# A change to a kernel

A Trainium2 kernel in raw Bass. Each change is traced through the code before it is run; then its result is given, and at the end why.

## The inputs

From the reference program:

~~~python
kernel_name = 'mk_cond_resid_d4_seqx_r4_0da226'
~~~

The reference program's inputs, by name, type and shape:

~~~text
x: float32 [2, 1024, 256]
cond_64: float32 [2, 64]
fside_16xSxS_0: float32 [16, 1024, 1024]
mask_BxS_bf1: bool [2, 1024]
mask_BxS_bk0: bool [2, 1024]
L0_cond_g_norm: float32 [256]
L0_cond_Wq: float32 [256, 1024]
L0_cond_Wkv: float32 [256, 128]
L0_cond_q_scale: float32 [64]
L0_cond_k_scale: float32 [64]
L0_cond_null_attn_bias: float32 [16]
L0_cond_w0: float32 [1, 256]
L0_cond_b0: float32 [256]
L0_cond_g0: float32 [256]
L0_cond_w1: float32 [256, 256]
L0_cond_b1: float32 [256]
L0_cond_g1: float32 [256]
L0_cond_w2: float32 [256, 16]
L0_cond_b2: float32 [16]
L0_cond_Wout: float32 [1024, 256]
L0_cond_g_out: float32 [256]
L1_cond_g_in: float32 [256]
L1_cond_null_attn_bias: float32 [16]
L1_cond_Wq: float32 [256, 1024]
L1_cond_Wkv: float32 [256, 128]
L1_cond_Wo: float32 [1024, 256]
L1_cond_g_out: float32 [256]
L2_cond_wt: float32 [8, 256]
L2_cond_wg: float32 [8, 64]
L2_cond_w_gate: float32 [8, 256, 128]
L2_cond_w_up: float32 [8, 256, 128]
L2_cond_w_down: float32 [8, 128, 256]
L2_cond_sw_gate: float32 [256, 256]
L2_cond_sw_up: float32 [256, 256]
L2_cond_sw_down: float32 [256, 256]
L3_cond_wt: float32 [8, 256]
L3_cond_wg: float32 [8, 64]
L3_cond_w_gate: float32 [8, 256, 128]
L3_cond_w_up: float32 [8, 256, 128]
L3_cond_w_down: float32 [8, 128, 256]
L3_cond_sw_gate: float32 [256, 256]
L3_cond_sw_up: float32 [256, 256]
L3_cond_sw_down: float32 [256, 256]
~~~

## The kernel

This version passes the check below. Parts that the changes do not touch are left out, as marked.

~~~python
import concourse.bass as bass
from concourse import mybir
from contextlib import ExitStack
F32 = mybir.dt.float32
F16 = mybir.dt.float16
I32 = mybir.dt.int32
U8 = mybir.dt.uint8
ALU = mybir.AluOpType
ACT = mybir.ActivationFunctionType
AX = mybir.AxisListType.X
P = 128
B, S, D = 2, 1024, 256
H, DH = 16, 64
INNER = H * DH
TILES = S // P
KC = D // P
HU = 4
HG = H // HU
UNITS = HG * B
STEPS = 2 * TILES
UW = HU * DH
E, M = 8, 128
# ... lines 23 to 27 left out
WS = 256.0
# ... lines 29 to 32 left out
class Plan:
    def __init__(self):
        self.steps = STEPS * UNITS * HU
        self.groups = []
# ... lines 37 to 43 left out
    def tile(self, n):
        return (n // (UNITS * HU)) % TILES
# ... lines 46 to 51 left out
    def at(self, n):
        return list(self.of(n)) if 0 <= n < self.steps else []
    def groups_done(self, n):
        return self.first_group[n + 1]
def model(nc, a, out):
    plan = Plan()
    N = plan.steps
    ctx = ExitStack()
    with ctx:
# ... lines 61 to 70 left out
        wq = [sb(f"wq{i}", [P, 2, KC, INNER], F16) for i in range(2)]
        wkv = [sb(f"wkv{i}", [P, 2, KC, 2 * DH], F16) for i in range(2)]
        wo = [sb(f"wo{i}", [P, 2, INNER // P, D], F16) for i in range(2)]
# ... lines 74 to 77 left out
        q_a = sb("q_a", [P, 2, HU * P], F16)
        q_b = sb("q_b", [P, 2, HU * P], F16)
        q_n = sb("q_n", [P, 2, UW])
        q_sq = sb("q_sq", [P, HU, DH])
        q_ss = sb("q_ss", [P, HU])
        q_r = sb("q_r", [P, HU])
        xt = sb("xt", [P, 2, 2, B, KC, P], F16)
        xn = sb("xn", [P, B, D])
# ... lines 86 to 88 left out
        k_d = sb("k_d", [P, B, 2 * DH])
# ... lines 90 to 93 left out
        probs = sb("probs", [P, 2, S])
        p_hi = sb("p_hi", [P, 4, 4 * P], F16)
        p_lo = sb("p_lo", [P, 4, 4 * P], F16)
        neg_null = sb("neg_null", [P, 2, HU])
        neg_max = sb("neg_max", [P, 2, HU])
        rows = sb("rows", [P, 2, HU])
        d_null = sb("d_null", [P, HU])
# ... lines 101 to 105 left out
        o_n = sb("o_n", [P, HU, DH])
        ot_hi = sb("ot_hi", [P, UW], F16)
        ot_lo = sb("ot_lo", [P, UW], F16)
        y_acc = sb("y_acc", [P, B, D])
# ... lines 110 to 112 left out
        y_s = sb("y_s", [P, D])
        ident = sb("ident", [P, P])
# ... lines 115 to 117 left out
        null_b = [sb(f"null_b{i}", [P, H]) for i in range(2)]
# ... lines 119 to 123 left out
        kn_a = sb("kn_a", [P, 2], F16)
        kn_b = sb("kn_b", [P, 2], F16)
# ... lines 126 to 143 left out
        xr = moe_w[:, 7168:7680].bitcast(F16).rearrange("p (a b c n) -> p a b c n", a=2, b=B, c=KC)
# ... lines 145 to 169 left out
        off_base, off_size, at = {}, {}, 0
        for name, size in sizes.items():
            off_base[name], off_size[name] = at, size
            at += size
        sc = [pb(f"sc{i}", [P, S]) for i in range(2)]
        tp = [pb(f"tp{i}", [P, 512]) for i in range(2)]
        op = pb("op", [P, 512])
        aux = pb("aux", [P, 512])
# ... lines 178 to 184 stand in the diff
            return aux, aux
        def sems(part, names):
            return {name: sem(part + "_" + name) for name in names.split()}
        setup = sems("setup", """mhalf ident rel kn0 place ones penalty big nss nrinv nkd nt nka nkb
                    mt cb lg lgh stats rstd z tanh h pt t mm tab""")
        s = sems("attn", """scores bias biased probs
# ... lines 191 to 195 left out
        f = sems("moe", """xt xt_hi xt_lo logit shifted exp comb gu tenth leaky h h_hi h_lo down y out""")
        job_done = sem("job_done")
# ... lines 198 to 205 left out
        def turned(t):
            dims = [list(d) for d in t.ap]
            step_, n_ = dims[-1]
            dims[-1] = [-step_, n_]
            return bass.AP(t.tensor, t.offset + (n_ - 1) * step_, dims)
# ... lines 211 to 238 left out
        job_end = []
        for jn, (_, ends_, gain, per) in enumerate(jobs):
# ... lines 241 to 256 left out
        def y_adds(u):
            T, at_ = divmod(u, UNITS)
            return T * (UNITS - B) + max(0, at_ - B + 1)
# ... lines 260 to 268 left out
        def load_bias(eng, g):
            step, hg = g // HG, g % HG
            layer, t = step // TILES, step % TILES
            w = P * (t + 1)
            if g >= 2:
                eng.wait_ge(s["biased"], UNITS // HG * HU * (g - 1))
# ... lines 275 to 278 left out
            else:
                src = a["fside_16xSxS_0"][hg * HU:(hg + 1) * HU, t * P:(t + 1) * P, 0:w]\
                    .rearrange("h p j -> p h j")
            eng.dma_start(bias[:, g % 2, :, 0:w], src).then_inc(s_bias[g % 2], 16)
        HEAD_LOADS = 13
# ... lines 284 to 290 stand in the diff
        def _(sp):
            load_job(sp, 0)
            load_job(sp, 1)
            sp.dma_start(w1_sb[:, :, :], a["L0_cond_w1"].rearrange("(k p) n -> p k n", p=P)).then_inc(s_in["w1"], 16)
# ... lines 295 to 315 left out
        def _(pool):
# ... lines 317 to 346 left out
            def piece(n):
                jn, hi, lo, at_, w, gain, gc = pieces[n]
# ... lines 349 to 355 left out
                gp.tensor_tensor(lo, src, hi, ALU.subtract).then_inc(job_done, 1)
# ... lines 357 to 362 left out
            split_to(job_end[0] + 5)
            pool.wait_ge(setup["nss"], 1)
            link(gp.tensor_tensor(null_r[:, :], null_r[:, :], mhalf[:, 0:1], ALU.pow))
            gp.tensor_scalar(null_r[:, :], null_r[:, :], 1e12, 1.0, ALU.min, ALU.mult).then_inc(setup["nrinv"], 1)
            for n in range(FIRST, LAST):
# ... lines 368 to 374 stand in the diff
                    if u >= 1:
                        pool.wait_ge(s["ot"], u)
# ... lines 377 to 383 stand in the diff
                        pool.wait_ge(s["q_nd"], u)
                    link(gp.tensor_tensor(q_r[:, :], q_ss[:, :], mhalf[:, 0:HU], ALU.pow))
                    link(gp.tensor_scalar(q_r[:, :], q_r[:, :], 1e12 / WS, 1.0, ALU.min, ALU.mult))
                    pool.wait_ge(s["q_na"], u + 1)
                    q_h = q_n[:, u % 2, :].rearrange("p (h d) -> p h d", h=HU)
                    gp.tensor_tensor(q_h, q_h, q_r[:, :].unsqueeze(2).to_broadcast([P, HU, DH]), ALU.mult)\
                        .then_inc(s["q_nd"], 1)
# ... lines 391 to 397 left out
                if k == 3 and 0 <= m < NU:
                    u = m
                    pool.wait_ge(s["probs"], HU * (u + 1))
# ... lines 401 to 411 left out
                for T in range(STEPS):
                    n0 = T * STEP_N
# ... lines 414 to 417 left out
                    if n == n0 - 11 and T < TILES:
                        pool.wait_ge(s["kv_act"], kv_acts(T))
                        link(gp.tensor_tensor(k_r[:, :], k_ss[:, :], mhalf[:, 0:B], ALU.pow))
                        gp.tensor_scalar(k_r[:, :], k_r[:, :], 1e12 / WS, 1.0, ALU.min, ALU.mult)\
                            .then_inc(s["kv_r"], 1)
# ... lines 423 to 429 stand in the diff
                        pool.wait_ge(s["y_acc"], y_adds(u) - 1)
                    y_t = y_acc[:, u % B, :]
                    gp.tensor_tensor(y_t, y_t, y_s[:, :], ALU.add).then_inc(s["y_acc"], 1)
# ... lines 433 to 443 stand in the diff
                        x_t = x[:, bt * TILES + T % TILES, :]
                        gp.tensor_tensor(x_t, x_t, y_t, ALU.add).then_inc(s["x_new"], 1)
                if n < 0 and split[0] < job_end[2]:
                    split_to(split[0] + 1)
                if k == 1 and job_end[2] <= split[0] < job_end[9] and n >= 2 * HU * load_at(pieces[split[0]][0]):
                    if split[0] == job_end[5]:
                        pool.wait_ge(table_in, 16)
                    if split[0] == job_end[8]:
                        pool.wait_ge(s["q_proj"], U0)
                    split_to(split[0] + 1)
            split_to(job_end[9])
            pool.wait_ge(s["biased"], N)
# ... lines 456 to 462 left out
        def _(act):
            ac = nc.scalar
# ... lines 465 to 484 left out
            def table_stage(p_):
                r, part = divmod(p_, 4)
                if part == 2:
                    act.wait_ge(setup["z"], r + 1)
                    ac.activation(re, rh, ACT.Tanh, scale=0.5).then_inc(setup["tanh"], 1)
                elif part == 3:
                    for kc in range(KC):
                        act.wait_ge(setup["pt"], KC * r + kc + 1)
# ... lines 493 to 497 left out
            ac.activation(kn_a[:, :], aux[:, 0:2 * P].rearrange("p (l n) -> p l n", l=2)[:, :, 0], ACT.Copy)\
                .then_inc(setup["nka"], 1)
            for n in range(FIRST, LAST):
                m, k = divmod(n, HU)
# ... lines 502 to 507 stand in the diff
                    u = plan.unit(i)
                    act.wait_ge(s["biased"], i + 1)
                    if i >= 2:
                        act.wait_ge(s["pt"], plan.groups_done(i - 2))
                    if i % HU == 0 and u >= 2:
                        act.wait_ge(s["denom"], u - 1)
# ... lines 514 to 552 stand in the diff
                        layer, t = divmod(T, TILES)
                        if n == n0 - 15:
                            act.wait_ge(s["xt"], T + 1)
                            if T >= 2:
                                act.wait_ge(s["q_proj"], UNITS * (T - 1))
                            ac.activation(xt[:, T % 2, 0, :, :, :].rearrange("p b c n -> p (b c n)"), second[:, :], ACT.Copy)\
                                .then_inc(s["xt_hi"], 1)
                            if layer == 0:
                                if T >= 1:
                                    act.wait_ge(s["q_proj"], UNITS * T)
                                else:
                                    act.wait_ge(setup["z"], 2)
                                ac.activation(xr[:, 0, :, :, :].rearrange("p b c n -> p (b c) n"),
                                              turned(second.rearrange("p (c n) -> p c n", n=P)), ACT.Copy)\
                                    .then_inc(s["xr_hi"], 1)
                        if n == n0 - 11:
                            act.wait_ge(s["kv"], T + 1)
                            if T >= 1:
                                act.wait_ge(s["kt"], T)
                            kv_ps = second[:, 0:B * 2 * DH].rearrange("p (b n) -> p b n", b=B)
                            if layer == 0:
                                for bt in range(B):
                                    ac.activation(k_sq[:, bt, :], kv_ps[:, bt, 0:DH], ACT.Square,
                                                  accum_out=k_ss[:, bt:bt + 1]).then_inc(s["kv_act"], 1)
                                    ac.activation(k_d[:, bt, 0:DH], kv_ps[:, bt, 0:DH], ACT.Copy).then_inc(s["kv_act"], 1)
                            else:
                                for i_ in range(2):
                                    ac.activation(k_d[:, :, i_ * DH:(i_ + 1) * DH], kv_ps[:, :, 0:DH], ACT.Copy,
                                                  scale=1.0 / WS).then_inc(s["kv_act"], 1)
                            ac.activation(v_s[layer][:, t::TILES, 0, :], kv_ps[:, :, DH:2 * DH], ACT.Copy, scale=1.0 / WS)\
                                .then_inc(s["kv_act"], 1)
                        if n == n0 - 7:
                            act.wait_ge(s["kt"], T + 1)
# ... lines 586 to 597 stand in the diff
                        gi = now[j]
                        nb = plan.groups[gi][2]
                        act.wait_ge(s["pt"], gi + 1)
                        if gi >= 4:
                            act.wait_ge(s["pv"], gi - 3)
# ... lines 603 to 606 left out
                if k == 3 and 0 <= m < NU:
                    u = m
                    act.wait_ge(s["d_null"], u + 1)
                    if u >= 1:
                        act.wait_ge(s["o_null"], u)
                    ac.activation(p_null[:, :], d_null[:, :], ACT.Exp).then_inc(s["p_null"], 1)
            def x_hi(cn):
                for kc, bank in enumerate((op, aux)):
                    act.wait_ge(f["xt"], KC * cn + kc + 1)
# ... lines 616 to 638 left out
        def _(dve):
# ... lines 640 to 714 left out
            ve.tensor_scalar(lg_half[:, :, :, :].rearrange("p l b e -> p (l b e)"), op[:, 64:96], 0.5, None, ALU.mult)\
                .then_inc(setup["lgh"], 1)
            dve.wait_ge(s_in["x"], 16)
            for n in range(FIRST, LAST):
                m, k = divmod(n, HU)
# ... lines 720 to 729 stand in the diff
                    ve.reciprocal(r_den[:, :], denom[:, :]).then_inc(s["r_den"], 1)
                i = n + 2
                if 0 <= i < N:
                    w = P * (plan.tile(i) + 1)
                    u = plan.unit(i)
                    g = i // (2 * HU)
                    dve.wait_ge(s["scores"], i + 1)
                    if i >= 2:
                        dve.wait_ge(s["probs"], i - 1)
                    if i % HU == 0:
                        dve.wait_ge(s["null"], u + 1)
                        if u >= 2:
                            dve.wait_ge(s["d_null"], u - 1)
# ... lines 743 to 751 left out
                for T in range(STEPS):
                    n0 = T * STEP_N
                    layer, t = divmod(T, TILES)
                    tiles = [bt * TILES + t for bt in range(B)]
                    if n == n0 - 17:
                        if layer == 1:
                            dve.wait_ge(s["x_new"], B * (T - TILES + 1))
# ... lines 759 to 764 left out
                    if n == n0 - 16:
                        dve.wait_ge(s["x_rs"], T + 1)
                        for bt in range(B):
                            last = ve.tensor_scalar(xn[:, bt, :], x[:, tiles[bt], :], mv[:, bt, 0:1],
                                                    rstd[:, bt:bt + 1], ALU.subtract, ALU.mult)
                        last.then_inc(s["xn"], 1)
                if k == 3 and 0 <= m + 2 < NU:
                    u = m + 2
# ... lines 773 to 780 stand in the diff
                        layer, t = divmod(T, TILES)
                        if n == n0 - 15:
                            dve.wait_ge(s["xt_hi"], T + 1)
                            if layer == 0:
                                dve.wait_ge(s["xr_hi"], T + 1)
                            ve.tensor_tensor(xt[:, T % 2, 1, :, :, :].rearrange("p b c n -> p (b c n)"), second[:, :],
                                             xt[:, T % 2, 0, :, :, :].rearrange("p b c n -> p (b c n)"), ALU.subtract)\
                                .then_inc(s["xt_lo"], 1)
                            if layer == 0:
                                ve.tensor_tensor(xr[:, 1, :, :, :].rearrange("p b c n -> p (b c) n"),
                                                 turned(second.rearrange("p (c n) -> p c n", n=P)),
                                                 xr[:, 0, :, :, :].rearrange("p b c n -> p (b c) n"), ALU.subtract)\
                                    .then_inc(s["xr_lo"], 1)
                        if n == n0 - 11:
                            dve.wait_ge(s["kv_act"], kv_acts(T))
                            kv_ps = second[:, 0:B * 2 * DH].rearrange("p (b n) -> p b n", b=B)
                            ve.scalar_tensor_tensor(v_s[layer][:, t::TILES, 1, :], kv_ps[:, :, DH:2 * DH], 1.0 / WS,
                                                    v_s[layer][:, t::TILES, 0, :], ALU.mult, ALU.subtract)\
                                .then_inc(s["kv_v"], 1)
                        if n == n0 - 7:
                            dve.wait_ge(s["k_hi"], T + 1)
                            cols = slice(t * P, (t + 1) * P)
# ... lines 803 to 824 stand in the diff
                        gi = now[j]
                        nb = plan.groups[gi][2]
                        dve.wait_ge(s["p_hi"], gi + 1)
                        ve.tensor_tensor(p_lo[:, gi % 4, 0:nb * P], tp[gi % 2][:, 0:nb * P],
# ... lines 829 to 835 stand in the diff
                        dve.wait_ge(s["q_nd"], u)
                    ve.reduce_sum(q_ss[:, :], q_sq[:, :, :], AX).then_inc(s["q_ss"], 1)
                for T in range(TILES):
                    if n == T * STEP_N - 10:
                        dve.wait_ge(s["kv_r"], T + 1)
                        for bt in range(B):
                            last = ve.scalar_tensor_tensor(k_d[:, bt, 0:DH], k_d[:, bt, 0:DH],
                                                           k_r[:, bt:bt + 1], k_scale[:, :], ALU.mult, ALU.mult)
                        last.then_inc(s["kv_d"], 1)
# ... lines 845 to 855 stand in the diff
            def x_lo(cn):
                for kc, bank in enumerate((op, aux)):
                    dve.wait_ge(f["xt_hi"], KC * cn + kc + 1)
                    ve.tensor_tensor(mx_lo[:, cn % 2, kc, :], bank[:, :], mx_hi[:, cn % 2, kc, :], ALU.subtract)\
                        .then_inc(f["xt_lo"], 1)
            def over_e(t_):
                return t_[:, :].unsqueeze(2).to_broadcast([P, CHUNK, E])
            def gate_shift(cn):
# ... lines 864 to 870 left out
                ve.tensor_tensor(gl[0][:, :, :], gl[2][:, :, :], over_e(gm[0]), ALU.subtract).then_inc(f["shifted"], 1)
# ... lines 872 to 932 left out
        def _(pe):
            te = nc.tensor
            def three(out_, l_hi, l_lo, r_hi, r_lo, first, last):
                te.matmul(out_, l_hi, r_hi, start=first, stop=False)
                te.matmul(out_, l_hi, r_lo, start=False, stop=False)
                return te.matmul(out_, l_lo, r_hi, start=False, stop=last)
# ... lines 939 to 971 left out
            for l in range(2):
                for kc in range(KC):
                    at_ = (l * KC + kc) * E
# ... lines 975 to 978 left out
            for l in range(2):
                for b in range(B):
                    at_ = 64 + (l * B + b) * E
# ... lines 982 to 987 left out
            def take(second_, *after):
                b_ = 2
                if free_banks(slot_n) and (second_ or slot_n % HU == 0):
                    b_ = slot_n % 2 if second_ else 1
                release(b_)
                free[b_] = after
            def pv(gi):
                n, j0, nb = plan.groups[gi]
                layer, h = plan.layer(n), n % HU
                bt = plan.unit(n) % B
                nk = plan.tile(n) + 1
                u = plan.unit(n)
                if gi == plan.first_group[n] and h == 0 and u >= 1:
                    pe.wait_ge(s["o_raw"], u)
                if gi == plan.first_group[n] and plan.unit(n) % UNITS == 0 and h == 0:
                    pe.wait_ge(s["kv_v"], plan.unit(n) // UNITS + 1)
                pe.wait_ge(s["p_lo"], gi + 1)
                o_h = op[:, h * DH:(h + 1) * DH]
                for jj in range(nb):
                    j = j0 + jj
                    v_hi = v_s[layer][:, bt * TILES + j, 0, :]
                    v_lo = v_s[layer][:, bt * TILES + j, 1, :]
                    cols = slice(jj * P, (jj + 1) * P)
                    last = three(o_h, p_hi[:, gi % 4, cols], p_lo[:, gi % 4, cols], v_hi, v_lo,
                                 j == 0, j == nk - 1)
                last.then_inc(s["pv"], 1)
            for n in range(FIRST, LAST):
# ... lines 1015 to 1018 left out
                first, second = banks(n)
                i = n + 3
                if 0 <= i < N:
# ... lines 1022 to 1026 left out
                    if h == 0:
                        pe.wait_ge(s["q_dup"], u + 1)
                        pe.wait_ge(s["q_lo"], 2 * (u + 1))
                        if u % UNITS == 0:
                            pe.wait_ge(s["k_lo"], u // UNITS + 1)
                    if i >= 2:
                        pe.wait_ge(s["biased"], i - 1)
                    cols = slice(h * P, (h + 1) * P)
# ... lines 1035 to 1038 left out
                    for c0 in range(0, w, 512):
                        cw = min(512, w - c0)
                        o_ = sc[i % 2][:, c0:c0 + cw]
                        te.matmul(o_, q_a[:, u % 2, cols], k_a[layer][:, bt, c0:c0 + cw], start=True, stop=False)
# ... lines 1043 to 1088 stand in the diff
                        layer, t = divmod(T, TILES)
                        if n == n0 - 15:
                            take(True, (s["xt_lo"], T + 1), (s["xr_lo"], min(T + 1, TILES)))
                            pe.wait_ge(s["xn"], T + 1)
                            for bt in range(B):
                                for kc in range(KC):
                                    at_ = (bt * KC + kc) * P
                                    last = te.transpose(second[:, at_:at_ + P], xn[:, bt, kc * P:(kc + 1) * P], ident[:, :])
                            last.then_inc(s["xt"], 1)
                        if n == n0 - 11:
                            take(True, (s["kv_v"], T + 1))
                            pe.wait_ge(s["xt_lo"], T + 1)
                            if t == 0:
                                pe.wait_ge(job_done, job_end[3 * layer])
                            for bt in range(B):
                                for kc in range(KC):
                                    last = three(second[:, bt * 2 * DH:(bt + 1) * 2 * DH],
                                                 xt[:, T % 2, 0, bt, kc, :], xt[:, T % 2, 1, bt, kc, :],
                                                 wkv[layer][:, 0, kc, :], wkv[layer][:, 1, kc, :],
                                                 kc == 0, kc == KC - 1)
                            last.then_inc(s["kv"], 1)
                        if n == n0 - 7:
                            take(True, (s["k_lo"], T + 1))
                            if layer == 0:
                                pe.wait_ge(s["k_dup"], T + 1)
# ... lines 1114 to 1142 stand in the diff
                        _, j0, nb = plan.groups[gi]
                        pe.wait_ge(s["probs"], n + 1)
                        if gi >= 2:
                            pe.wait_ge(s["p_lo"], gi - 1)
                        for jj in range(nb):
                            last = te.transpose(tp[gi % 2][:, jj * P:(jj + 1) * P],
                                                probs[:, n % 2, (j0 + jj) * P:(j0 + jj + 1) * P], ident[:, :])
                        last.then_inc(s["pt"], 1)
                    if j < len(before):
# ... lines 1152 to 1157 stand in the diff
                    if cn == 0:
                        release(2)
                        pe.wait_ge(s["x_new"], STEPS * B)
                    else:
                        pe.wait_ge(f["xt_lo"], KC * (cn - 1) + kc + 1)
# ... lines 1163 to 1169 left out
                    last.then_inc(f["xt"], 1)
            def logits(cn):
                layer = cn // CHUNKS
                pe.wait_ge(f["xt_lo"], KC * (cn + 1))
                for i_ in range(CHUNK):
                    cols = slice(i_ * P, (i_ + 1) * P)
# ... lines 1176 to 1197 left out
            def down(en):
# ... lines 1199 to 1206 left out
                for i_ in range(CHUNK):
                    if i_ % 2 == 0 and en >= 1:
                        pe.wait_ge(f["y"], CHUNK * (en - 1) + i_ + 2)
                    cols = slice(i_ * P, (i_ + 1) * P)
# ... lines 1211 to 1242 left out
~~~

## The check

Each version is built for the chip and then run in the instruction-level simulator with its race detector on. The run must end, and the outputs must be finite and agree with the reference within bounds. A version can fail by a data race, a semaphore race, a deadlock, NaN or inf, wrong values, a read of memory that it has not written, or a refusal by the build. The simulator fills memory that was never written with NaN and refuses most reads of bytes that still belong to an earlier tile.

## Change 1, to the kernel above

~~~diff
--- before.py
+++ after.py
@@ -178,7 +178,7 @@
         def heads(t, e):
             return t.rearrange("p (c e q) -> p e c q", e=2, q=P)[:, e]
         def free_banks(n):
-            return 0 <= n < N - 4 and all(plan.tile(i) < TILES // 2 for i in range(n + 1, n + 4))
+            return 0 <= n < N - 6 and all(plan.tile(i) < TILES // 2 for i in range(n + 1, n + 6))
         def banks(n):
             if free_banks(n):
                 return sc[1][:, 512:1024] if n % HU == 0 else aux, sc[n % 2][:, 512:1024]
@@ -284,7 +284,7 @@
         NU = N // HU
         U0 = NU // 2
         STEP_N = UNITS * HU
-        FIRST, LAST = -20, N + 8
+        FIRST, LAST = -20, N + 9
         TABLE_AT = {-17: 4, -15: 5, -14: 6, -10: 7, -8: 8}
         block = ctx.enter_context(nc.Block())
         @block.sync
@@ -368,7 +368,7 @@
                 m, k = divmod(n, HU)
                 if TABLE_AT.get(n) == 4:
                     rel_rstd(1)
-                if k == 1 and 1 <= m <= NU:
+                if k == 2 and 1 <= m <= NU:
                     u = m - 1
                     pool.wait_ge(s["o_raw"], u + 1)
                     pool.wait_ge(s["r_den"], u + 1)
@@ -377,7 +377,7 @@
                     gp.tensor_tensor(o_n[:, :, :], o_raw[:, :, :],
                                      r_den[:, :].unsqueeze(2).to_broadcast([P, HU, DH]), ALU.mult)\
                         .then_inc(s["o_n"], 1)
-                if k == 2 and 0 <= m + 3 < U0:
+                if k == 3 and 0 <= m + 3 < U0:
                     u = m + 3
                     pool.wait_ge(s["q_ss"], u + 1)
                     if u >= 1:
@@ -423,7 +423,7 @@
                     if n == n0 - 9 and T < TILES:
                         pool.wait_ge(s["kv_d"], T + 1)
                         gp.tensor_copy(k_d[:, :, DH:2 * DH], k_d[:, :, 0:DH]).then_inc(s["k_dup"], 1)
-                if k == 0 and 2 <= m <= NU + 1 and (m - 2) % UNITS >= B:
+                if k == 1 and 2 <= m <= NU + 1 and (m - 2) % UNITS >= B:
                     u = m - 2
                     pool.wait_ge(s["y_s"], u + 1)
                     if y_adds(u) >= 2:
@@ -433,11 +433,11 @@
                 for p_ in range(STEPS * B):
                     T, bt = divmod(p_, B)
                     mu = T * UNITS + (HG - 1) * B + bt
-                    if n == HU * (mu + 2) + 1:
+                    if n == HU * (mu + 2) + 2:
                         pool.wait_ge(s["y_st"], p_ + 1)
                         link(gp.tensor_scalar(y_rs[:, :], y_mv[:, 1:2], EPS, 0.0, ALU.add, ALU.add))
                         gp.tensor_tensor(y_rs[:, :], y_rs[:, :], mhalf[:, 0:1], ALU.pow).then_inc(s["y_rs"], 1)
-                    if n == HU * (mu + 2) + 3:
+                    if n == HU * (mu + 2) + 4:
                         pool.wait_ge(s["y_n"], p_ + 1)
                         y_t = y_acc[:, bt, :]
                         link(gp.tensor_tensor(y_t, y_t, g_out[T // TILES][:, :], ALU.mult))
@@ -502,6 +502,46 @@
                 if n in TABLE_AT:
                     table_stage(TABLE_AT[n])
                 first, second = banks(n)
+                was_first, was_second = banks(n - 1)
+                if k == 1 and 0 <= m - 2 < NU:
+                    u = m - 2
+                    act.wait_ge(s["y"], u + 1)
+                    if u % UNITS < B:
+                        if u >= UNITS:
+                            act.wait_ge(s["x_new"], (u // UNITS - 1) * B + u % B + 1)
+                        dst = y_acc[:, u % B, :]
+                    else:
+                        if y_adds(u) >= 2:
+                            act.wait_ge(s["y_acc"], y_adds(u) - 1)
+                        dst = y_s[:, :]
+                    ac.activation(dst, was_first[:, 0:D], ACT.Copy, scale=1.0 / WS).then_inc(s["y_s"], 1)
+                if k == 3 and 0 <= m + 2 < NU:
+                    u = m + 2
+                    act.wait_ge(s["q_t"], u + 1)
+                    if u >= 2:
+                        act.wait_ge(s["scores"], HU * (u - 1))
+                    for e in range(2):
+                        ac.activation(heads(q_b[0:DH, u % 2, :], e),
+                                      was_first[e * DH:(e + 1) * DH, 0:UW].rearrange("p (c q) -> p c q", q=P), ACT.Copy)\
+                            .then_inc(s["q_hi"], 1)
+                    act.wait_ge(s["q_hi"], 2 * (u + 1))
+                    ac.activation(q_a[0:DH, u % 2, :], q_b[0:DH, u % 2, :], ACT.Copy).then_inc(s["q_dup"], 1)
+                if k == 2 and 0 <= m + 3 < NU:
+                    u = m + 3
+                    act.wait_ge(s["q_proj"], u + 1)
+                    if u < U0:
+                        if u >= 1:
+                            act.wait_ge(s["q_ss"], u)
+                        ac.activation(q_sq[:, :, :].rearrange("p h d -> p (h d)"), was_first[:, 0:UW], ACT.Square)\
+                            .then_inc(s["q_sq"], 1)
+                    ac.activation(q_n[:, u % 2, :], was_first[:, 0:UW], ACT.Copy, scale=1.0 if u < U0 else DH ** -0.5 / WS)\
+                        .then_inc(s["q_na"], 1)
+                if k == 0 and 0 <= m - 2 < NU:
+                    u = m - 2
+                    act.wait_ge(s["ot"], u + 1)
+                    o_t = was_first[:, 0:UW].rearrange("p (c q) -> p c q", q=P)
+                    ac.activation(ot_hi[:, :].rearrange("p (c q) -> p c q", q=P), turned(o_t) if u < U0 else o_t,
+                                  ACT.Copy).then_inc(s["ot_hi"], 1)
                 i = n + 1
                 if 0 <= i < N:
                     w = P * (plan.tile(i) + 1)
@@ -514,39 +554,6 @@
                     ac.activation(probs[:, i % 2, 0:w], biased[:, i % 2, 0:w], ACT.Exp,
                                   bias=neg_max[:, u % 2, i % HU:i % HU + 1], scale=-1.0,
                                   accum_out=rows[:, u % 2, i % HU:i % HU + 1]).then_inc(s["probs"], 1)
-                if k == 0 and 0 <= m - 2 < NU:
-                    u = m - 2
-                    act.wait_ge(s["y"], u + 1)
-                    if u % UNITS < B:
-                        if u >= UNITS:
-                            act.wait_ge(s["x_new"], (u // UNITS - 1) * B + u % B + 1)
-                        dst = y_acc[:, u % B, :]
-                    else:
-                        if y_adds(u) >= 2:
-                            act.wait_ge(s["y_acc"], y_adds(u) - 1)
-                        dst = y_s[:, :]
-                    ac.activation(dst, first[:, 0:D], ACT.Copy, scale=1.0 / WS).then_inc(s["y_s"], 1)
-                if k == 3 and 0 <= m + 2 < NU:
-                    u = m + 2
-                    act.wait_ge(s["q_t"], u + 1)
-                    if u >= 2:
-                        act.wait_ge(s["scores"], HU * (u - 1))
-                    for e in range(2):
-                        ac.activation(heads(q_b[0:DH, u % 2, :], e),
-                                      first[e * DH:(e + 1) * DH, 0:UW].rearrange("p (c q) -> p c q", q=P), ACT.Copy)\
-                            .then_inc(s["q_hi"], 1)
-                    act.wait_ge(s["q_hi"], 2 * (u + 1))
-                    ac.activation(q_a[0:DH, u % 2, :], q_b[0:DH, u % 2, :], ACT.Copy).then_inc(s["q_dup"], 1)
-                if k == 1 and 0 <= m + 3 < NU:
-                    u = m + 3
-                    act.wait_ge(s["q_proj"], u + 1)
-                    if u < U0:
-                        if u >= 1:
-                            act.wait_ge(s["q_ss"], u)
-                        ac.activation(q_sq[:, :, :].rearrange("p h d -> p (h d)"), first[:, 0:UW], ACT.Square)\
-                            .then_inc(s["q_sq"], 1)
-                    ac.activation(q_n[:, u % 2, :], first[:, 0:UW], ACT.Copy, scale=1.0 if u < U0 else DH ** -0.5 / WS)\
-                        .then_inc(s["q_na"], 1)
                 def small():
                     for T in range(STEPS):
                         n0 = T * STEP_N
@@ -586,12 +593,6 @@
                             ac.activation(k_a[layer][:, :, t * P:(t + 1) * P],
                                           second[:, 0:B * P].rearrange("p (b n) -> p b n", b=B), ACT.Copy)\
                                 .then_inc(s["k_hi"], 1)
-                    if k == 2 and 0 <= m - 1 < NU:
-                        u = m - 1
-                        act.wait_ge(s["ot"], u + 1)
-                        o_t = second[:, 0:UW].rearrange("p (c q) -> p c q", q=P)
-                        ac.activation(ot_hi[:, :].rearrange("p (c q) -> p c q", q=P), turned(o_t) if u < U0 else o_t,
-                                      ACT.Copy).then_inc(s["ot_hi"], 1)
                 now = plan.at(n)
                 for j in range(max(1, len(now))):
                     if j < len(now):
@@ -720,10 +721,11 @@
                 if n in TABLE_AT:
                     table_stage(TABLE_AT[n])
                 first, second = banks(n)
-                if k == 1 and 1 <= m <= NU:
+                was_first, was_second = banks(n - 1)
+                if k == 2 and 1 <= m <= NU:
                     u = m - 1
                     dve.wait_ge(s["o_null"], u + 1)
-                    dve.wait_ge(s["pv"], plan.groups_done(n - 2))
+                    dve.wait_ge(s["pv"], plan.groups_done(n - 3))
                     ve.tensor_tensor(o_raw[:, :, :], op[:, 0:UW].rearrange("p (h d) -> p h d", h=HU),
                                      o_null[:, :, :], ALU.add).then_inc(s["o_raw"], 1)
                     dve.wait_ge(s["denom"], u + 1)
@@ -773,8 +775,26 @@
                     dve.wait_ge(s["q_hi"], 2 * (u + 1))
                     for e in range(2):
                         ve.tensor_tensor(heads(q_a[DH:P, u % 2, :], e),
-                                         first[e * DH:(e + 1) * DH, 0:UW].rearrange("p (c q) -> p c q", q=P),
+                                         was_first[e * DH:(e + 1) * DH, 0:UW].rearrange("p (c q) -> p c q", q=P),
                                          heads(q_b[0:DH, u % 2, :], e), ALU.subtract).then_inc(s["q_lo"], 1)
+                if k == 1 and 0 <= m + 1 < NU:
+                    u = m + 1
+                    hg = (u % UNITS) // B
+                    dve.wait_ge(s["q_null"], u + 1)
+                    if 0 <= m - 2 < NU:
+                        dve.wait_ge(s["y_s"], m - 1)
+                    if u >= 2:
+                        dve.wait_ge(s["d_null"], u - 1)
+                    ve.scalar_tensor_tensor(neg_null[:, u % 2, :], was_first[:, UW:UW + HU], -1.0,
+                                            null_b[u // U0][:, hg * HU:(hg + 1) * HU], ALU.mult, ALU.subtract)\
+                        .then_inc(s["null"], 1)
+                if k == 0 and 0 <= m - 2 < NU:
+                    u = m - 2
+                    dve.wait_ge(s["ot_hi"], u + 1)
+                    o_t = was_first[:, 0:UW].rearrange("p (c q) -> p c q", q=P)
+                    ve.tensor_tensor(ot_lo[:, :].rearrange("p (c q) -> p c q", q=P), turned(o_t) if u < U0 else o_t,
+                                     ot_hi[:, :].rearrange("p (c q) -> p c q", q=P), ALU.subtract)\
+                        .then_inc(s["ot_lo"], 1)
                 def small():
                     for T in range(STEPS):
                         n0 = T * STEP_N
@@ -803,22 +823,6 @@
                             ve.tensor_tensor(k_b[layer][0:DH, :, cols],
                                              second[0:DH, 0:B * P].rearrange("p (b n) -> p b n", b=B),
                                              k_a[layer][0:DH, :, cols], ALU.subtract).then_inc(s["k_lo"], 1)
-                    if k == 0 and 0 <= m + 1 < NU:
-                        u = m + 1
-                        hg = (u % UNITS) // B
-                        dve.wait_ge(s["q_null"], u + 1)
-                        if u >= 2:
-                            dve.wait_ge(s["d_null"], u - 1)
-                        ve.scalar_tensor_tensor(neg_null[:, u % 2, :], second[:, 0:HU], -1.0,
-                                                null_b[u // U0][:, hg * HU:(hg + 1) * HU], ALU.mult, ALU.subtract)\
-                            .then_inc(s["null"], 1)
-                    if k == 2 and 0 <= m - 1 < NU:
-                        u = m - 1
-                        dve.wait_ge(s["ot_hi"], u + 1)
-                        o_t = second[:, 0:UW].rearrange("p (c q) -> p c q", q=P)
-                        ve.tensor_tensor(ot_lo[:, :].rearrange("p (c q) -> p c q", q=P), turned(o_t) if u < U0 else o_t,
-                                         ot_hi[:, :].rearrange("p (c q) -> p c q", q=P), ALU.subtract)\
-                            .then_inc(s["ot_lo"], 1)
                 now = plan.at(n)
                 for j in range(max(1, len(now))):
                     if j < len(now):
@@ -829,7 +833,7 @@
                                          p_hi[:, gi % 4, 0:nb * P], ALU.subtract).then_inc(s["p_lo"], 1)
                     if j == 0:
                         small()
-                if k == 1 and 0 <= m + 3 < U0:
+                if k == 2 and 0 <= m + 3 < U0:
                     u = m + 3
                     dve.wait_ge(s["q_sq"], u + 1)
                     if u >= 1:
@@ -845,11 +849,11 @@
                 for p_ in range(STEPS * B):
                     T, bt = divmod(p_, B)
                     mu = T * UNITS + (HG - 1) * B + bt
-                    if n == HU * (mu + 2) + 1:
+                    if n == HU * (mu + 2) + 2:
                         dve.wait_ge(s["y_acc"], y_adds(mu))
                         link(ve.bn_stats(y_st[:, :], y_acc[:, bt, :]))
                         ve.bn_aggr(y_mv[:, :], y_st[:, :]).then_inc(s["y_st"], 1)
-                    if n == HU * (mu + 2) + 2:
+                    if n == HU * (mu + 2) + 3:
                         dve.wait_ge(s["y_rs"], p_ + 1)
                         ve.tensor_scalar(y_acc[:, bt, :], y_acc[:, bt, :], y_mv[:, 0:1], y_rs[:, 0:1],
                                          ALU.subtract, ALU.mult).then_inc(s["y_n"], 1)
@@ -1043,46 +1047,6 @@
                         last = te.matmul(o_, q_b[:, u % 2, cols], k_b[layer][:, bt, c0:c0 + cw],
                                          start=False, stop=True)
                     last.then_inc(s["scores"], 1)
-                if k == 0 and 0 <= m - 2 < NU:
-                    u = m - 2
-                    layer, hg = u // U0, (u % UNITS) // B
-                    take(False, (s["y_s"], u + 1))
-                    pe.wait_ge(s["ot_lo"], u + 1)
-                    if u % U0 == 0:
-                        pe.wait_ge(job_done, job_end[3 * layer + 2])
-                    for cc in range(UW // P):
-                        rows_ = hg * (UW // P) + cc
-                        last = three(first[:, 0:D], ot_hi[:, cc * P:(cc + 1) * P], ot_lo[:, cc * P:(cc + 1) * P],
-                                     wo[layer][:, 0, rows_, :], wo[layer][:, 1, rows_, :],
-                                     cc == 0, cc == UW // P - 1)
-                    last.then_inc(s["y"], 1)
-                if k == 3 and 0 <= m + 2 < NU:
-                    u = m + 2
-                    take(False, (s["q_lo"], 2 * (u + 1)))
-                    pe.wait_ge(s["q_na"], u + 1)
-                    if u < U0:
-                        pe.wait_ge(s["q_nd"], u + 1)
-                    for c in range(UW // P):
-                        last = te.transpose(first[:, c * P:(c + 1) * P], q_n[:, u % 2, c * P:(c + 1) * P], ident[:, :])
-                    last.then_inc(s["q_t"], 1)
-                if k == 1 and 0 <= m + 3 < NU:
-                    u = m + 3
-                    layer = u // U0
-                    T, hg, bt = u // UNITS, (u % UNITS) // B, u % B
-                    take(False, (s["q_na"], u + 1), (s["q_sq"], min(u + 1, U0)))
-                    if hg == 0:
-                        if layer == 0:
-                            pe.wait_ge(s["xr_lo"], T + 1)
-                        pe.wait_ge(s["xt_lo"], T + 1)
-                        if T % TILES == 0:
-                            pe.wait_ge(job_done, job_end[3 * layer + 1])
-                    for kc in range(KC):
-                        cols = slice(hg * UW, (hg + 1) * UW)
-                        x_q = xr if layer == 0 else xt[:, T % 2]
-                        last = three(first[:, 0:UW], x_q[:, 0, bt, kc, :], x_q[:, 1, bt, kc, :],
-                                     wq[layer][:, 0, kc, cols], wq[layer][:, 1, kc, cols],
-                                     kc == 0, kc == KC - 1)
-                    last.then_inc(s["q_proj"], 1)
                 def small():
                     for T in range(STEPS):
                         n0 = T * STEP_N
@@ -1114,29 +1078,7 @@
                             for bt in range(B):
                                 last = te.transpose(second[:, bt * P:(bt + 1) * P], k_d[:, bt, :], ident[:, :])
                             last.then_inc(s["kt"], 1)
-                    if k == 0 and 0 <= m + 1 < NU:
-                        u = m + 1
-                        layer = u // U0
-                        take(True, (s["null"], u + 1))
-                        pe.wait_ge(s["q_dup"], u + 1)
-                        pe.wait_ge(s["q_lo"], 2 * (u + 1))
-                        if u == 0:
-                            pe.wait_ge(setup["big"], 1)
-                        for h in range(HU):
-                            cols = slice(h * P, (h + 1) * P)
-                            te.matmul(second[:, h:h + 1], q_a[:, u % 2, cols], kn_a[:, layer:layer + 1], start=True, stop=False)
-                            last = te.matmul(second[:, h:h + 1], q_b[:, u % 2, cols], kn_b[:, layer:layer + 1],
-                                             start=False, stop=True)
-                        last.then_inc(s["q_null"], 1)
-                    if k == 2 and 0 <= m - 1 < NU:
-                        u = m - 1
-                        take(True, (s["ot_lo"], u + 1))
-                        pe.wait_ge(s["o_n"], u + 1)
-                        o_f = o_n[:, :, :].rearrange("p h d -> p (h d)")
-                        for cc in range(UW // P):
-                            last = te.transpose(second[:, cc * P:(cc + 1) * P], o_f[:, cc * P:(cc + 1) * P], ident[:, :])
-                        last.then_inc(s["ot"], 1)
-                now, before = plan.at(n), plan.at(n - 1)
+                now, before = plan.at(n), plan.at(n - 2)
                 for j in range(max(1, len(now), len(before))):
                     if j < len(now):
                         gi = now[j]
@@ -1152,6 +1094,73 @@
                         pv(before[j])
                     if j == 0:
                         small()
+                if k == 0:
+                    after = []
+                    if 0 <= m - 2 < NU:
+                        after.append((s["y_s"], m - 1))
+                    if 0 <= m + 1 < NU:
+                        after.append((s["null"], m + 2))
+                    take(False, *after)
+                if k == 0 and 0 <= m + 1 < NU:
+                    u = m + 1
+                    layer = u // U0
+                    pe.wait_ge(s["q_dup"], u + 1)
+                    pe.wait_ge(s["q_lo"], 2 * (u + 1))
+                    if u == 0:
+                        pe.wait_ge(setup["big"], 1)
+                    for h in range(HU):
+                        cols = slice(h * P, (h + 1) * P)
+                        te.matmul(first[:, UW + h:UW + h + 1], q_a[:, u % 2, cols], kn_a[:, layer:layer + 1], start=True, stop=False)
+                        last = te.matmul(first[:, UW + h:UW + h + 1], q_b[:, u % 2, cols], kn_b[:, layer:layer + 1],
+                                         start=False, stop=True)
+                    last.then_inc(s["q_null"], 1)
+                if k == 0 and 0 <= m - 2 < NU:
+                    u = m - 2
+                    layer, hg = u // U0, (u % UNITS) // B
+                    pe.wait_ge(s["ot_lo"], u + 1)
+                    if u % U0 == 0:
+                        pe.wait_ge(job_done, job_end[3 * layer + 2])
+                    for cc in range(UW // P):
+                        rows_ = hg * (UW // P) + cc
+                        last = three(first[:, 0:D], ot_hi[:, cc * P:(cc + 1) * P], ot_lo[:, cc * P:(cc + 1) * P],
+                                     wo[layer][:, 0, rows_, :], wo[layer][:, 1, rows_, :],
+                                     cc == 0, cc == UW // P - 1)
+                    last.then_inc(s["y"], 1)
+                if k == 2 and 0 <= m + 2 < NU:
+                    u = m + 2
+                    take(False, (s["q_lo"], 2 * (u + 1)))
+                    pe.wait_ge(s["q_na"], u + 1)
+                    if u < U0:
+                        pe.wait_ge(s["q_nd"], u + 1)
+                    for c in range(UW // P):
+                        last = te.transpose(first[:, c * P:(c + 1) * P], q_n[:, u % 2, c * P:(c + 1) * P], ident[:, :])
+                    last.then_inc(s["q_t"], 1)
+                if k == 1 and 0 <= m + 3 < NU:
+                    u = m + 3
+                    layer = u // U0
+                    T, hg, bt = u // UNITS, (u % UNITS) // B, u % B
+                    take(False, (s["q_na"], u + 1), (s["q_sq"], min(u + 1, U0)))
+                    if hg == 0:
+                        if layer == 0:
+                            pe.wait_ge(s["xr_lo"], T + 1)
+                        pe.wait_ge(s["xt_lo"], T + 1)
+                        if T % TILES == 0:
+                            pe.wait_ge(job_done, job_end[3 * layer + 1])
+                    for kc in range(KC):
+                        cols = slice(hg * UW, (hg + 1) * UW)
+                        x_q = xr if layer == 0 else xt[:, T % 2]
+                        last = three(first[:, 0:UW], x_q[:, 0, bt, kc, :], x_q[:, 1, bt, kc, :],
+                                     wq[layer][:, 0, kc, cols], wq[layer][:, 1, kc, cols],
+                                     kc == 0, kc == KC - 1)
+                    last.then_inc(s["q_proj"], 1)
+                if k == 3 and 0 <= m - 1 < NU:
+                    u = m - 1
+                    take(False, (s["ot_lo"], u + 1))
+                    pe.wait_ge(s["o_n"], u + 1)
+                    o_f = o_n[:, :, :].rearrange("p h d -> p (h d)")
+                    for cc in range(UW // P):
+                        last = te.transpose(first[:, cc * P:(cc + 1) * P], o_f[:, cc * P:(cc + 1) * P], ident[:, :])
+                    last.then_inc(s["ot"], 1)
             def x_t(cn):
                 ch = cn % CHUNKS
                 for kc, bank in enumerate((op, aux)):
~~~

### Trace

1. The diff, hunk by hunk.
- `free_banks`: look-ahead grows to `n + 1 .. n + 5`, limit `N - 6`; decides between aux and the upper sc banks.
- `LAST` becomes `N + 9`.
- Pool: `o_n` k 1→2, `q_nd` k 2→3, `y_acc` add k 0→1, `y_rs` and `x_new` one slot later.
- ACT: y, q_hi/q_dup, q_sq/q_na and ot_hi move to the top of the iteration and read `was_first`, the bank of n-1.
- DVE: o_raw at k 2 with `groups_done(n - 3)`; q_lo, null and ot_lo read `was_first`; null now sits in columns `UW:UW+HU`; q_ss and y statistics move one slot later.
- PE: `before = plan.at(n - 2)`; null, y, q_t, q_proj and ot move to the end of the iteration, after `small()`, all in `first`.

2. Constants: UNITS = 8, STEP_N = 32, N = 512, NU = 128, U0 = 64. Last unit 127: PE y at n = 516, ACT at 517, statistics at 518, `y_n` at 519, `x_new` at 4·(127+2)+4 = 520. `LAST` = 521 includes it.

3. Do bank names agree one slot apart? PE y and null at k 0, readers at k 1; q_proj 1→2; q_t 2→3; ot at 4m+3 for unit m-1, readers at the next k 0 with `m - 2`, the same unit. `banks(n - 1)` gives the bank PE wrote. They agree.

4. Null and y share one bank: columns 256–259 and 0–255. Each null group has `start=True` and finishes before the next opens, and y opens after them. The Trainium skill (PSUM) says `first_mm` clears bits, not data, so null values survive. Could DVE read null while PE writes y or ACT reads y? DVE has `dve.wait_ge(s["y_s"], m - 1)`, and y_s(m-2) follows y(m-2). No collision.

5. The pv lag of two. DVE o_raw for unit m-1 at 4m+2 needs step 4m-1; PE issues its pv at 4m+1. Unit m's first pv is at 4m+2 and waits `o_raw` ≥ m. For p_hi, with two groups per step g, g+1, PE transposes g and then issues pv(g-4). ACT's wait `pv` ≥ g-3 asks for exactly that, and g+1 asks for pv(g-3), issued next. At the tile 3→4 boundary one group per step precedes, so less is asked. No cycle here, on groups of at most four blocks.

6. Upper sc banks. At k 0 the output is in sc[1] upper. Score n+5 uses sc[1], but its tile is below 4 by the new range. Score n+7, at PE iteration n+4, waits `biased` ≥ n+6, which DVE reaches after null, which followed y_s. Ordered.

7. The `small()` slots are n0-15, n0-11 and n0-7, all k 1. PE's order at k 1 has reversed: formerly q_proj preceded `small()`; now `small()` precedes q_proj. Who waits for whom within that iteration?
At n0-15 PE takes the second bank with `take(True, (s["xt_lo"], T + 1), (s["xr_lo"], min(T + 1, TILES)))` and transposes xn. Later in the same iteration q_proj does `take(False, (s["q_na"], u + 1), ...)`, whose `release(b_)` waits for whatever the bank's last taker recorded.
ACT at n0-15, for layer 0 and T ≥ 1, has `act.wait_ge(s["q_proj"], UNITS * T)` before `xr_hi`. That is unit 8T-1. PE issues it where 4m+1 = 32T-15, so m = 8T-4 and u = m+3 = 8T-1: this very iteration.

8. Is that a cycle? First T = 1, n = 17. `free_banks(17)` looks at 18..22, tile 0, true. Second is sc[1] upper (b_ = 1); q_proj at k 1 takes aux (b_ = 2), whose recorded wait is `ot_lo`. PE passes, q_proj reaches 8, ACT goes on. Is q_proj's other wait `xr_lo` in the way? It applies only for hg == 0; unit 7 has hg = 3. T = 1 passes.
T = 4, n = 113: steps 114..118 are tile 3, free, passes likewise.

9. T = 5, n = 160-15 = 145, k = 1, m = 36, u = 39. `free_banks(145)` looks at 146..150, and 146 // 32 = 4, which is not below 4: false. `banks(145)` is `aux, aux`, and both takes use b_ = 2.
PE: `small()` takes aux, records xt_lo ≥ 6 and xr_lo ≥ 6, and increments `xt` to 6. After the now/before loop, q_proj for unit 39 calls `take(False, ...)`, releasing bank 2: it waits xr_lo ≥ 6.
ACT: writes `xt_hi`, then `act.wait_ge(s["q_proj"], 40)`. Only units 0..38 have been issued, so the count is 39. It stops before `xr_hi`.
DVE: with `if layer == 0: dve.wait_ge(s["xr_hi"], T + 1)` it stops before `xt_lo` and `xr_lo`.
PE therefore waits for xr_lo, DVE for xr_hi, ACT for q_proj = 40, and that matmul lies behind PE's own wait. Each queue passes its waits in order, so nothing else can supply the 40th increment.

10. Could the old order have had the same ring? There q_proj(39) was issued before `small()` at 145, with its release tied to an earlier user, so `q_proj` reached 40 first. The new placement creates the ring. The body of `release` is left out; its use as the guard before reusing a bank, and the recorded (semaphore, value) pairs, show it to be a wait. Even were it satisfied early, DVE also stops before the xt_lo that is recorded.

11. Remaining places. q_nd(0) on pool at n = -9 waits q_ss(0), from DVE at -10, after q_proj(0) at PE -11: forward only. The ACT y wait on `x_new` is at 4(mu+4)+1 against pool 4(mu+3): forward. q_hi at k 3 waits scores ≤ 4m+3, issued at PE 4m: forward. Which bank the table stages use is left out, and it stays undecided.

12. Weighing: the cycle at n = 145 (T = 5) is certain on every schedule; no earlier race or bad value was found in the printed lines. The run is forecast to stop in a deadlock of PE, DVE and ACT around q_proj, xr_hi and xr_lo.

Verdict before the run: it deadlocks (chance of passing: 3 in 100).

### Result

The version deadlocked.

~~~text
DeadlockException: Deadlock detected!
simulate(): machine quiescent with 9 timeline(s) still parked — deadlock:
  Core 0: ACT waits for PE, PE waits for DVE, DVE waits for ACT.
  Core 0: ACT is stuck at I-5432 (Activation, kernel.py:572): attn_q_proj (Sem135) is 39 and must be >= 40. PE I-22841 (Matmult, kernel.py:942) would add 1, but comes 6 instructions after I-22835, where PE is stuck; 88 more instructions would add to it.
  Core 0: PE is stuck at I-22835 (EventSemaphore, just before kernel.py:940): attn_xt_lo (Sem151) is 5 and must be >= 6. DVE I-12464 (TensorTensor, kernel.py:806) would add 1, but DVE is stuck at it; 10 more instructions would add to it.
  Core 0: DVE is stuck at I-12464 (TensorTensor, kernel.py:806): attn_xr_hi (Sem152) is 5 and must be >= 6. ACT I-5432 (Activation, kernel.py:572) would add 1, but ACT is stuck at it; 2 more instructions would add to it.
  Core 0: SP is stuck at I-107 (DMACopy, kernel.py:282): attn_biased (Sem129) is 148 and must be >= 152. DVE I-40345 (ISA, kernel.py:749) would add 1, but comes 9 instructions after I-12464, where DVE is stuck; 363 more instructions would add to it.
  Core 0: PL is stuck at I-1375 (EventSemaphore, just before kernel.py:377): attn_o_raw (Sem168) is 35 and must be >= 36. DVE I-12470 (TensorTensor, kernel.py:729) would add 1, but comes 4 instructions af
~~~

## Trying a fix

Step 9 found this ring: ACT at `attn_q_proj` 39 of 40, PE inside the release before that matmul at `attn_xt_lo` 5 of 6, DVE at `attn_xr_hi` 5 of 6. A repair must put the shared-bank transpose after unit 39's projection and its readers.

~~~diff
--- before.py
+++ after.py
@@ -559,5 +559,5 @@
                         n0 = T * STEP_N
                         layer, t = divmod(T, TILES)
-                        if n == n0 - 15:
+                        if n == n0 - 14:
                             act.wait_ge(s["xt"], T + 1)
                             if T >= 2:
@@ -800,5 +800,5 @@
                         n0 = T * STEP_N
                         layer, t = divmod(T, TILES)
-                        if n == n0 - 15:
+                        if n == n0 - 14:
                             dve.wait_ge(s["xt_hi"], T + 1)
                             if layer == 0:
@@ -1052,5 +1052,5 @@
                         n0 = T * STEP_N
                         layer, t = divmod(T, TILES)
-                        if n == n0 - 15:
+                        if n == n0 - 14:
                             take(True, (s["xt_lo"], T + 1), (s["xr_lo"], min(T + 1, TILES)))
                             pe.wait_ge(s["xn"], T + 1)
~~~

At n0-14 ACT copies the projection out at its top, before its `small()`, so PE can release aux, and `q_proj` has already reached 8T. The query transpose then waits only for readers in that slot. Units at n0-11 still find `xt_lo` and `xr_lo`. The other two slots wait for no projection of their own iteration. The risk is the partly left-out table stage at -14 and the even second bank, whose guard before wide scores still appears sufficient. Chance of passing: 77 in 100.

The patched version passed the check.

The pass confirms that one step later frees the ring: a cure. The run included the table stage at -14, but some of its lines are left out, so why the two can share that slot cannot be checked here. The patched version was not run on a chip. The patch gives up one step of slack before `n0 - 11`. "Step 9 found this ring" says too much: PE's stop at `attn_xt_lo` and the counts of 5 of 6 come from the message. "A repair must put" is too strong: a separate bank would also part the two. "waits only for readers in that slot" is false: the query transpose also waits for `q_na` and, below `U0`, `q_nd`.

## Why change 1 failed

The rule: an in-order queue may not wait, before an instruction, for something that needs that instruction's own increment. It comes from program order on the three queues and the shared bank.

Before the change, `q_proj` preceded `small()` on PE, and ACT copied it out ahead of its own `small()`.

A chip would hang too: no timing meets these waits, and the Trainium skill's page on debugging hangs lists unsatisfiable semaphore waits as a cause.

The trace in hindsight. The forecast was right, and step 9 decided it.

One detail in step 9 is false: "PE therefore waits for xr_lo". The message has PE parked at `xt_lo`, the first pair in the take. Step 12 repeats it with "around q_proj, xr_hi and xr_lo".

Steps 9 and 10 rested on the left-out body of `release`; PE's parked wait bears out their reading. Step 11 left the table stages' bank open. The patched version passes with its transposes beside the stage at -14, but that does not show which bank the table stages use.

To carry over. When a block moves behind another on an in-order queue, check whether any wait that it now stands behind, such as the release of a PSUM bank that both take, depends through other engines on an increment of the moved block. Where the bank choice varies, test the first trip at which it changes, not only the early ones.
